# A change to a kernel

A Trainium2 kernel in raw Bass. Each change is traced through the code before it is run; then its result is given, and at the end why.

## The inputs

The reference program's inputs, by name, type and shape:

~~~text
x: float32 [1250, 512]
src: int32 [20000]
dst: int32 [20000]
edge_attr_4: float32 [20000, 4]
edge_attr_8: float32 [20000, 8]
L0_gnn_Wq: float32 [512, 512]
L0_gnn_Wk: float32 [512, 512]
L0_gnn_Wv: float32 [512, 512]
L0_gnn_Wo: float32 [512, 512]
L0_gnn_ln1_g: float32 [512]
L0_gnn_ln1_b: float32 [512]
L0_gnn_ln2_g: float32 [512]
L0_gnn_ln2_b: float32 [512]
L0_gnn_W1: float32 [512, 256]
L0_gnn_b1: float32 [256]
L0_gnn_W2: float32 [256, 512]
L0_gnn_b2: float32 [512]
L0_ffn_gate_w: float32 [8, 512]
L0_ffn_gate_b: float32 [8]
L0_ffn_w1: float32 [8, 512, 2048]
L0_ffn_b1: float32 [8, 2048]
L0_ffn_w2: float32 [8, 2048, 512]
L0_ffn_b2: float32 [8, 512]
L1_gnn_W_up0: float32 [128, 128]
L1_gnn_W_up1: float32 [128, 128]
L1_gnn_W_mlp1: float32 [8, 64]
L1_gnn_W_mlp2: float32 [64, 64]
L1_gnn_W_mlp3: float32 [64, 64]
L1_gnn_W_mlp4: float32 [64, 512]
L1_gnn_W_out0: float32 [256, 128]
L1_gnn_W_out1: float32 [256, 128]
L1_ffn_Wr_sp: float32 [512, 8]
L1_ffn_br_sp: float32 [8]
L1_ffn_Wr_fq: float32 [512, 8]
L1_ffn_br_fq: float32 [8]
L1_ffn_Ws1: float32 [512, 256]
L1_ffn_bs1: float32 [256]
L1_ffn_Ws2: float32 [256, 512]
L1_ffn_bs2: float32 [512]
L1_ffn_W1_sp: float32 [8, 512, 256]
L1_ffn_b1_sp: float32 [8, 256]
L1_ffn_W2_sp: float32 [8, 256, 512]
L1_ffn_b2_sp: float32 [8, 512]
L1_ffn_W1_fq: float32 [8, 512, 256]
L1_ffn_b1_fq: float32 [8, 256]
L1_ffn_W2_fq: float32 [8, 256, 512]
L1_ffn_b2_fq: float32 [8, 512]
~~~

## The kernel

This version passes the check below. Parts that the changes do not touch are left out, as marked.

~~~python
import math
from contextlib import ExitStack
import concourse.bass as bass
from concourse import mybir
F32 = mybir.dt.float32
F16 = mybir.dt.float16
F32R = mybir.dt.float32r
I32 = mybir.dt.int32
U32 = mybir.dt.uint32
ALU = mybir.AluOpType
ACT = mybir.ActivationFunctionType
X_AXIS = mybir.AxisListType.X
NODES, DIM, EDGES = 1250, 512, 20000
P = 125
TILES = NODES // P
KC = DIM // 128
HEADS, DK = 8, 64
LANES, EPP = 128, 1
HALFB, BLOCKS, REGIONS, REGION, CRING = 64, 2 * TILES, 4, 1024, 12
# ... lines 20 to 23 left out
BATCH = 16
# ... lines 25 to 34 left out
CHUNKS = [(0, 512), (512, 512), (1024, NODES - 1024)]
EXPERTS = 8
CAP0 = int(1.2 * NODES / EXPERTS)
ROWS0 = CAP0 + 1
SPLIT = 32
HALF0 = ROWS0 // 2
HALF0_PARTS = ((0, HALF0 // 16 * 16), (HALF0 // 16 * 16, HALF0))
TILE_PARTS = ((0, P // 8 * 8), (P // 8 * 8, P))
HID0 = 2048
MC0 = HID0 // 128
EXTRA = 8
WIDE_ROW = DIM + EXTRA
# ... lines 47 to 54 left out
        self.engine, self.done, self.n = engine, done, 0
# ... lines 56 to 59 left out
def gnn_moe_gnn_moe(nc, I, out):
# ... lines 61 to 65 left out
    def tile_in(stack):
        return lambda name, shape, dt=F32: stack.enter_context(nc.sbuf_tensor(fresh(name), shape, dt))
    def bank_in(stack):
        return lambda name, shape, dt=F32: stack.enter_context(nc.psum_tensor(fresh(name), shape, dt))
    finished = []
    def sems_in(stack):
        def allocate(*names):
            handles = [nc.alloc_semaphore(name=fresh(n)) for n in names]
            stack.callback(finished.extend, handles)
            return handles
        return allocate
# ... lines 77 to 82 left out
    def dram(name, shape, dt=F32):
        return nc.dram_tensor(name, shape, dt, kind="Internal").ap()
    rec_dram = dram("rec_dram", (SLOTS, REC))
# ... lines 86 to 93 stand in the diff
    with top:
        sb = tile_in(top)
        X128 = sb("X", [128, TILES, DIM])
        X = X128[0:P]
        FT = sb("FT", [128, KC, NODES])
        ident = sb("ident", [128, 128])
        ones = sb("ones", [128, 128])
        before = sb("before", [128, 128])
        earlier = sb("earlier", [128, 128])
# ... lines 103 to 107 left out
        def front(KT, V, turnI, spotI, endI):
            with ExitStack() as st:
# ... lines 110 to 116 left out
                stats_done, root_done, applied, turned, turned_moved = sems_in(st)(
                    "ln_stats", "ln_root", "ln_applied", "x_turned", "turned_moved")
                done, moved, upper_moved, v_moved = sems_in(st)(
# ... lines 120 to 131 left out
                base, grp = sb("base", [LANES, BLOCKS]), sb("grp", [LANES, BLOCKS])
# ... lines 133 to 146 left out
                stats, mv = sb("stats", [P, TILES, 6]), sb("mv", [P, TILES, 2])
# ... lines 148 to 152 left out
                jobs = [(which, j, c0, cn) for which in range(2) for j in range(KC) for c0, cn in CHUNKS]
# ... lines 154 to 159 left out
                with nc.Block() as block:
                    @block.sync
                    def _(sp):
# ... lines 163 to 176 left out
                        sp.dma_start(X[0:120], x_rows[0:120]).then_inc(x_in, 16)
                        sp.dma_start(X[120:P], x_rows[120:P]).then_inc(x_in, 16)
                        for i, name in enumerate(("L0_gnn_Wq", "L0_gnn_Wk", "L0_gnn_Wv")):
# ... lines 180 to 185 stand in the diff
                            zeros_in += fill_zeros(sp, target[NODES:NODES + 128, :], zeroed)
                        for j in range(KC):
                            sp.wait_ge(moved, (j + 1) * len(CHUNKS))
# ... lines 189 to 192 left out
                        sp.wait_ge(zeroed, zeros_in)
                    @block.gpsimd
                    def _(pool):
# ... lines 196 to 205 left out
                        nc.gpsimd.iota(numbers[:], pattern=[[1, GROUPS]], base=0, channel_multiplier=0,
                                       allow_small_or_imprecise_dtypes=True)
                        nc.gpsimd.iota(count[:], pattern=[[1, 128]], base=0, channel_multiplier=0,
                                       allow_small_or_imprecise_dtypes=True)
                        nc.gpsimd.iota(zeros[:, DIM + 4:WIDE_ROW], pattern=[[0, 4]], base=NODES, channel_multiplier=1,
                                       allow_small_or_imprecise_dtypes=True)
                        nc.gpsimd.memset(zeros[:, 0:DIM + 4], 0.0).then_inc(consts, 1)
                        pool.wait_ge(consts, 1)
                        nc.gpsimd.affine_select(out=before[:], in_=before[:], compare_op=ALU.is_ge, fill=1.0,
                                                base=0, pattern=[[-1, 128]], channel_multiplier=1)
                        nc.gpsimd.affine_select(out=ident[:], in_=ident[:], compare_op=ALU.not_equal, fill=1.0,
                                                base=0, pattern=[[-1, 128]], channel_multiplier=1)
                        nc.gpsimd.affine_select(out=earlier[:], in_=earlier[:], compare_op=ALU.is_ge, fill=1.0,
                                                base=0, pattern=[[1, 128]], channel_multiplier=-1).then_inc(consts, 1)
# ... lines 220 to 401 left out
                mv = sb("mv", [P, TILES, 2])
# ... lines 403 to 448 left out
        def turning(stack, src, dst, chunks, ready=None):
            chunks = chunks or [lambda t, k=k: src[:, t, 128 * k:128 * (k + 1)] for k in range(KC)]
            ps = bank_in(stack)("ps", [128, 4, 512])
            turned, moved = sems_in(stack)("turned", "moved")
# ... lines 453 to 622 left out
                S = sb("S", [P, 2, NODES])
# ... lines 624 to 685 left out
                        def step(r, par, h, earlier, after):
                            i = 2 * r + par
                            n = HEADS * i + h
                            if after >= 2:
                                pe.wait_ge(masked, n + 2)
                                ahead = (HEADS * par + h + 2) // HEADS
                                scores(ahead % 2, (h + 2) % HEADS, r + 1 + ahead // 2)
                            if earlier >= 2:
                                if h % 2 == 0:
                                    pe.wait_ge(copied, 2 * n)
                                if h == 2:
                                    pe.wait_ge(normed, i + 1)
                                values(par if h >= 2 else 1 - par, (h // 2 - 1) % PAIRS, h % 2)
                                if h == 1:
                                    spread_inverse(1 - par, i)
                            if after >= 1:
                                pe.wait_ge(copied, 2 * (n + 1))
                                pe.wait_ge(probs_ready, n + 2)
                                turn((h + 1) % HEADS)
# ... lines 705 to 747 left out
                        def step(r, par, h, earlier, after):
                            i = 2 * r + par
                            n = HEADS * i + h
                            if after >= 2:
                                dve.wait_ge(turned, 2 * (n + 1))
                                ahead = (HEADS * par + h + 2) // HEADS
                                mask(n + 2, ahead % 2, (h + 2) % HEADS, r + 1 + ahead // 2)
                            if h == 1 and earlier >= 2:
                                normalise(i - 1, 1 - par)
                            if after >= 1:
                                if earlier >= 3:
                                    dve.wait_ge(valued, pairs_before(r, par, h))
                                copy(n + 1, h + 1)
                            if h == 3 and i + 1 < TILES:
                                deepen(i + 1)
                            if h == HEADS - 1:
                                dve.wait_ge(probs_ready, n + 1)
                                nc.vector.reciprocal(rz[:], z[:, par, :]).then_inc(inverse, 1)
                                nc.vector.tensor_scalar(has[:], mx[:, par, h:h + 1], 1e20, None, ALU.is_lt).then_inc(inverse, 1)
                                dve.wait_ge(inverse, 3 * i + 2)
                                nc.vector.tensor_scalar(rz_wide[:], rz[:].unsqueeze(2).to_broadcast([P, HEADS, DK]),
                                                        has[:], None, ALU.mult).then_inc(inverse, 1)
# ... lines 770 to 792 left out
                        def step(r, par, h, earlier, after):
                            n = 2 * HEADS * r + HEADS * par + h
                            if h == 1 and earlier >= 2:
                                lift(2 * r + par - 1, 1 - par)
                            if after >= 2:
                                ahead = (HEADS * par + h + 2) // HEADS
                                exp(n + 2, ahead % 2, (h + 2) % HEADS)
                            if after >= 1:
                                if earlier >= 3:
                                    act.wait_ge(valued, pairs_before(r, par, h))
                                copy(n + 1, h + 1)
# ... lines 804 to 821 left out
                mixed, stats1, root1, steps, normed1 = sems_in(st)("mixed", "stats1", "root1", "steps", "normed1")
# ... lines 823 to 834 left out
                st6, mv = sb("st6", [P, 3, 6]), sb("mv", [P, 3, 2, 2])
# ... lines 836 to 1088 left out
        def edge_inputs(stack):
# ... lines 1090 to 1097 left out
            def load(sp):
# ... lines 1099 to 1108 left out
        def edge_layers(stack, inputs, banks):
# ... lines 1110 to 1113 left out
            stored = sems_in(stack)(*[f"hidden_stored{b}" for b in range(4)])
# ... lines 1115 to 1123 left out
            def on_pe(pe, step):
# ... lines 1125 to 1144 left out
            def on_act(act, step):
# ... lines 1146 to 1152 left out
                else:
                    if stage == 3 and batch >= 4:
                        act.wait_ge(stored[batch % 4], 16 * (batch // 4))
                    dst = (h1[:, x, 0:cols], h2[:, x, 0:cols], h3[:, batch % 4, 0:cols])[stage - 1]
                    nc.scalar.activation(dst, banks[x][:, 0:cols], ACT.Silu, scale=scales[stage - 1]).then_inc(out[x], 1)
            def store(sp, batch):
                cols = 64 * min(8, ETILES - 8 * batch)
                sp.wait_ge(out[batch % 2], 4 * (batch // 2) + 4)
                sp.dma_start(h3_dram[:, 512 * batch:512 * batch + cols], h3[:, batch % 4, 0:cols]).then_inc(stored[batch % 4], 16)
            def all_stored(sp):
# ... lines 1163 to 1169 stand in the diff
                    "place_steps", "nodes_numbered", "w8_ready", "turned", "first_out", "second_out", "compared", "ranked")
                upper_in, lower_in, unit_in, rows_in, owned, own_ready, bases_ready, slot_steps, sent = sems_in(st)(
                    "upper_in", "lower_in", "unit_in", "rows_in", "owned", "own_ready", "bases_ready", "slot_steps", "rows_sent")
                idxF = sb("idxF", [P, TILES, 2])
                oh = sb("oh", [P, 2, TILES, EXPERTS])
                w8, tmp, routed = (sb("w8", [P, TILES, EXPERTS]), sb("tmp", [P, TILES, EXPERTS]),
                                   sb("routed", [P, TILES, EXPERTS]))
# ... lines 1177 to 1187 stand in the diff
                ps = pb("ps", [128, 2, 2048])
                wide = [P, TILES, EXPERTS]
                OWN = 1280
                layer_pe, layer_act, store_hidden, all_stored = edge_layers(st, edges, [ps[:, x, 1536:2048] for x in range(2)])
                LAYERS = 8 * -(-ECHUNKS // 2)
                FIRST, SECOND = 8, 24
                with nc.Block() as block:
                    @block.sync
                    def _(sp):
# ... lines 1197 to 1203 stand in the diff
                        column = zeros[:SPLIT + EXPERTS, 0:1]
                        nc.gpsimd.tensor_copy(unit[:], column.to_broadcast([SPLIT + EXPERTS, EXPERTS]))
                        nc.gpsimd.tensor_copy(w8T[:], column.to_broadcast([SPLIT + EXPERTS, NODES])).then_inc(zeroed, 1)
# ... lines 1207 to 1213 stand in the diff
                            step(nc.gpsimd.tensor_tensor(mine, parts[:, t, :, 0], parts[:, t, :, 1], ALU.add))
                            step(nc.gpsimd.tensor_tensor(mine, mine, parts[:, t, :, 2], ALU.add))
                            step(nc.gpsimd.tensor_scalar(kept[:, t, :], mine, CAP0 - 0.5, None, ALU.is_lt))
                            step(nc.gpsimd.tensor_tensor(mine, mine, base[:, t, :], ALU.add))
# ... lines 1218 to 1220 left out
                            for c in range(2):
                                pool.indirect_dma_start(
                                    out=xin0, out_offset=bass.IndirectOffsetOnAxis(ap=slot_in[:, t, c:c + 1], axis=0),
                                    in_=N[:, t, :], in_offset=None).then_inc(sent, 16)
                        pool.wait_ge(sent, 16 * 2 * TILES)
# ... lines 1226 to 1232 stand in the diff
                        for c in range(2):
                            step(nc.vector.tensor_tensor(oh[:, c], e8, idxF[:, :, c:c + 1].to_broadcast(wide), ALU.is_equal))
                        step(nc.vector.tensor_tensor(routed[:], oh[:, 0], oh[:, 1], ALU.add))
                        step(nc.vector.tensor_scalar(routed[:], routed[:], -1.0, None, ALU.add))
                        step(nc.vector.tensor_tensor(w8[:], oh[:, 0], best[:, :, 0:1].to_broadcast(wide), ALU.mult))
# ... lines 1238 to 1240 left out
                        dve.sem_inc(w8_ready, 1)
                        dve.wait_ge(zeroed, 1)
                        for first in (0, SPLIT):
                            rows = slice(first, first + EXPERTS)
                            nc.vector.tensor_copy(unit[rows, :], ident[rows, rows]).then_inc(unit_in, 1)
                        dve.wait_ge(numbered, 1)
                        step(nc.vector.tensor_copy(nodeF[:], node[:]))
# ... lines 1248 to 1253 stand in the diff
                                                w8T[0:EXPERTS, :].bitcast(F32).rearrange("e (t n) -> e t n", n=P), ALU.subtract
                                                ).then_inc(lower_in, 1)
                        for c, copied in enumerate((first_out, second_out)):
# ... lines 1257 to 1263 left out
                        dve.sem_inc(own_ready, 1)
                        for n in range(2 * TILES):
# ... lines 1266 to 1269 left out
                            if t > 0:
                                nc.vector.tensor_scalar(junk[:, n % 2, 0:P * t], full[:, 0:P * t], mine, None, ALU.is_ge, ALU.add,
                                                        accum_out=parts[:, t, c, 0:1])
                            nc.vector.tensor_scalar(junk[:, n % 2, P * t:NODES], full[:, P * t:NODES], mine, None,
                                                    ALU.is_gt, ALU.add, accum_out=parts[:, t, c, 1:2])
# ... lines 1275 to 1287 stand in the diff
                            layer_pe(pe, step)
# ... lines 1289 to 1291 left out
                        for c in range(2):
# ... lines 1293 to 1296 left out
                            last.then_inc(turned, 1)
# ... lines 1298 to 1337 left out
        def fill_zeros(sp, target, zeroed):
            starts = range(0, target.shape[0], 128)
            for r in starts:
                m = min(128, target.shape[0] - r)
                sp.dma_start(target[r:r + m, :], zeros[:m, 0:target.shape[1]]).then_inc(zeroed, 16)
            return 16 * len(starts)
        def row_scatter(stack, src, slots, choices, target):
            (sent,) = sems_in(stack)("rows_sent")
            def program(pool):
                for t in range(TILES):
                    for c in range(choices):
                        pool.indirect_dma_start(
                            out=target, out_offset=bass.IndirectOffsetOnAxis(ap=slots[:, t, c:c + 1], axis=0),
                            in_=src[:, t, :], in_offset=None).then_inc(sent, 16)
                pool.wait_ge(sent, 16 * TILES * choices)
            return program
        def first_weights(stack):
            sb = tile_in(stack)
            W1, W2 = sb("W1_0", [128, KC, HID0]), sb("W2_0", [128, MC0, DIM])
            w1_loaded, w2_loaded, b_loaded = sems_in(stack)("w1_loaded0", "w2_loaded0", "b_loaded")
            b1raw, b2raw = sb("b1raw", [EXPERTS * MC0, 128]), sb("b2raw", [EXPERTS * KC, 128])
            def load(sp):
# ... lines 1360 to 1363 left out
            return (W1, W2, w1_loaded, w2_loaded, b1raw, b2raw, b_loaded), load
        def experts0(first):
            with ExitStack() as st:
                sb, pb = tile_in(st), bank_in(st)
# ... lines 1368 to 1384 stand in the diff
                hid = sb("hid", [128, MC0, ROWS0])
                hid_ps, y_ps, turn_ps = pb("hid_ps", [128, 4, 512]), pb("y_ps", [128, 2, 512]), pb("turn_ps", [128, 2, 512])
                with nc.Block() as block:
                    def load_rows(sp, e, b):
                        rows = xin0[bass.ds(e * ROWS0, ROWS0), :].rearrange("(c p) d -> p c d", p=HALF0)
                        for p0, p1 in HALF0_PARTS:
                            sp.dma_start(xe[b][p0:p1], rows[p0:p1]).then_inc(x_loaded[b], 16)
# ... lines 1392 to 1398 left out
                    def _(sp):
# ... lines 1400 to 1403 left out
                        with sp.Fori(0, EXPERTS // 2 - 1) as r:
# ... lines 1405 to 1435 stand in the diff
                        nc.tensor.transpose(y_ps[:, 0, 0:EXPERTS * MC0], b1raw[:], ident[:])
                        nc.tensor.transpose(y_ps[:, 1, 0:EXPERTS * KC], b2raw[:], ident[:EXPERTS * KC, :EXPERTS * KC]
                                            ).then_inc(b_turned, 1)
                        pe.wait_ge(b_ready, 2)
                        pe.sem_inc(back_moved, 2)
                        def turn(r, b):
                            e = 2 * r + b
                            pe.wait_ge(x_loaded[b], 32 * (r + 1))
                            for c in range(2):
                                if not (isinstance(r, int) and e == 0):
                                    pe.wait_ge(back_moved, 2 * (e - 1) + c + 1)
# ... lines 1447 to 1450 left out
                        def back(e, x_tiles):
                            pe.wait_ge(y_moved, KC * (e + 1))
# ... lines 1453 to 1494 left out
                    def _(act):
                        act.wait_ge(b_turned, 1)
                        nc.scalar.activation(b1T[:], y_ps[:, 0, 0:EXPERTS * MC0], ACT.Copy).then_inc(b_ready, 1)
                        nc.scalar.activation(b2T[:], y_ps[:, 1, 0:EXPERTS * KC], ACT.Copy).then_inc(b_ready, 1)
# ... lines 1499 to 1505 left out
                        def hidden(e):
                            for m in range(MC0):
                                act.wait_ge(hid_done, MC0 * e + m + 1)
                                nc.scalar.activation(hid[:, m, :], hid_ps[:, m % 4, 0:ROWS0], ACT.Gelu,
                                                     bias=b1T[:, bass.ds(e * MC0 + m, 1)]).then_inc(hid_moved, 1)
                        rows_in(0)
                        with act.Fori(0, EXPERTS - 1) as e:
                            hidden(e)
                            rows_in(e + 1)
# ... lines 1515 to 1565 stand in the diff
                def turn(t):
                    pe.wait_ge(normed, t + 1)
                    if t >= 1:
                        pe.wait_ge(moved, t)
# ... lines 1570 to 1572 left out
                    last.then_inc(turned, 1)
                def mix(t):
                    pe.wait_ge(moved, t + 1)
                    if t >= 2:
                        pe.wait_ge(rows_out, t - 1)
# ... lines 1578 to 1580 left out
                    last.then_inc(mixed, 1)
                pe.wait_ge(wup_in, 32)
# ... lines 1583 to 1587 left out
            def on_act(act):
# ... lines 1589 to 1603 left out
                def lift(t):
                    act.wait_ge(mixed, t + 1)
                    nc.scalar.activation(out_rows[:, t, :], up_ps[t % 2][:P, :], ACT.Copy, scale=1.0 / math.sqrt(MUL)).then_inc(rows_out, 1)
# ... lines 1607 to 1616 left out
            def on_dve(dve, between):
                step = Chain(dve, steps)
                def scale(t):
                    dve.wait_ge(root_done, t + 1)
# ... lines 1621 to 1644 stand in the diff
            LOOPS = (len(SIZES) - 1) // 2
            OHY, SUMS, LAG = 4, 4, 2
            with ExitStack() as st:
# ... lines 1648 to 1651 left out
                arrived = sems_in(st)(*[f"rows_arrived{t}" for t in range(BATCH)])
                h3_in = sems_in(st)("hidden_in0", "hidden_in1")
                (w_loaded, w_scaled, cleared, local, weighed, products, summed, taken, idx_ready, numbered, one_hots, weighted,
                 tick) = sems_in(st)(
# ... lines 1656 to 1661 left out
                idx = sb("idx", [128, 2, BATCH], I32)
                rows = sb("rows", [128, BATCH, DIM])
                lane = sb("lane", [128, HALFB])
                oh, ohy = sb("oh", [128, 2, BATCH, HALFB]), sb("ohy", [128, OHY, 4, HALFB])
# ... lines 1666 to 1672 stand in the diff
                        for par in range(2):
                            body(2 * r + par, par, BATCH)
# ... lines 1675 to 1679 left out
                    return SIZES[g + 1] if g + 1 < len(SIZES) else 0
                with nc.Block() as block:
# ... lines 1682 to 1688 stand in the diff
                        for c in range(ECHUNKS):
                            if c == 2:
                                store_rows(sp)
# ... lines 1692 to 1695 left out
                    @block.gpsimd
                    def _(pool):
# ... lines 1698 to 1704 stand in the diff
                            nc.gpsimd.tensor_copy(idx[:, par, 0:tiles], srcI[:, bass.ds(BATCH * g, tiles)]).then_inc(idx_ready, 1)
                            pool.wait_ge(idx_ready, g + 2)
                            pool.sem_inc(tick, 1)
                            for t in range(tiles):
                                pool.wait_ge(products, BATCH * g + t + 1)
                                pool.sem_inc(tick, 1)
                                pool.indirect_dma_start(
                                    out=rows[:, t, :], out_offset=None, in_=up_dram,
                                    in_offset=bass.IndirectOffsetOnAxis(ap=idx[:, par, t:t + 1], axis=0)
                                ).then_inc(arrived[t], 16)
                        rounds(pool, gather)
                    @block.tensor
                    def _(pe):
# ... lines 1718 to 1726 left out
                        def sum_tile(t):
                            first, last_of = t % EPP == 0, t % EPP == EPP - 1
# ... lines 1729 to 1795 left out
                        def between(t):
                            if t < 2:
                                first = CLEARED_BY_DVE + 2 * t
                                nc.vector.memset(MSG[:, first:first + 2, :], 0.0).then_inc(cleared, 1)
                            elif t == LATE:
                                dve.wait_ge(recs_loaded, 16)
                                nc.vector.tensor_copy(srcI[:], RECS[:, :, 0]).then_inc(idx_ready, 1)
                                nc.vector.memset(local_dst[:, GROUPS:, :], -1.0)
                                nc.vector.tensor_tensor(local_dst[:, 0:GROUPS], RECS[:, :, 1].rearrange("p (g t) -> p g t", t=EPP),
                                                        low[:].unsqueeze(2).to_broadcast([128, GROUPS, EPP]), ALU.subtract
                                                        ).then_inc(local, 1)
                            elif t == LATE + 1:
                                dve.wait_ge(w_loaded, 32)
                                nc.vector.tensor_scalar(W4[:], W4[:], SILU_2MOM / math.sqrt(EHID), None, ALU.mult).then_inc(w_scaled, 1)
                                dve.wait_ge(w_scaled, 1)
                                nc.vector.tensor_scalar(W4[:, 384:512], W4[:, 384:512], 1 / math.sqrt(3), None, ALU.mult
                                                        ).then_inc(w_scaled, 1)
                            elif t == LATE + 2:
                                dve.wait_ge(numbered, 1)
                                dve.wait_ge(local, 1)
                                mark(0, 0, BATCH)
# ... lines 1817 to 1861 left out
                st6, mv = sb("st6", [P, TILES, 6]), sb("mv", [P, TILES, 2])
# ... lines 1863 to 2148 left out
        def bank_weights(stack, bank, up=None):
# ... lines 2150 to 2160 left out
        def tile_biases(stack, expertI):
            RING = 5
# ... lines 2163 to 2180 left out
        def experts1(expertI, first, space, N_rows, slots_of_second, biases, shared_stored, result):
            KEPT, FETCHED = 4, 5
            RING, (b1_in, b1B, load_b1), (b2_in, b2B, load_b2) = biases
            FC = FF1 // 128
            N = 2 * TT1
            with ExitStack() as st:
# ... lines 2187 to 2211 left out
                with nc.Block() as block:
# ... lines 2213 to 2249 left out
                        def fetch(n):
                            pool.wait_ge(ids_in, n + 1)
                            if n == 0:
                                pool.wait_ge(shared_stored, 32 * TILES)
                            if n == TT1:
                                for u in range(FETCHED):
                                    pool.wait_ge(sent_on[u], 16 * len(range(u, TT1, FETCHED)))
                            if n >= FETCHED:
                                pool.wait_ge(sent_on[n % FETCHED], 16 * (n // FETCHED))
                            pool.indirect_dma_start(
                                out=got[n % FETCHED], out_offset=None, in_=(x_shared, x_first)[n // TT1],
                                in_offset=bass.IndirectOffsetOnAxis(ap=nodeI[:, n:n + 1], axis=0)).then_inc(arrived[n % FETCHED], 16)
# ... lines 2262 to 2329 left out
                    def _(act):
                        def x_back(n):
# ... lines 2332 to 2350 left out
                    def _(dve):
                        def weigh(n):
# ... lines 2353 to 2355 left out
                            rows = got[n % FETCHED]
                            nc.vector.scalar_tensor_tensor(out=rows, in0=ye[n % KEPT], scalar=gate[:, n:n + 1], in1=rows,
                                                           op0=ALU.mult, op1=ALU.add).then_inc(weighed, 1)
                        for s in range(N + 4):
# ... lines 2360 to 2370 left out
                            if 2 <= s < N + 2:
# ... lines 2372 to 2376 left out
                                nc.vector.tensor_tensor(ye[n % KEPT], y_ps[:, n % 2, :], b2B[n % RING][:], ALU.add
                                                        ).then_inc(y_moved, 1)
# ... lines 2379 to 2382 left out
        with ExitStack() as attention:
            sb1 = tile_in(attention)
# ... lines 2385 to 2388 left out
            LA = sb1("LA", [P, TILES, NODES])
            QS, tiles_scored, q_split, stage, split = query_tiles(attention)
            count_edges(LA, stage, split, turnI, spotI, endI)
            attend(KT, V, LA, FT, QS, tiles_scored, q_split, stage, split)
# ... lines 2393 to 2412 stand in the diff
                top_of, slots = sb2("top_of", [P, 2 * TILES]), sb2("slots", [128, 2 * TILES], I32)
                expertI = sb2("expertI", [P, 2 * TT1], I32)
                biases, load_first_biases = tile_biases(ffn, expertI)
                space = MSG[:].rearrange("p b n -> p (b n)")
                N = space[:P, 0:TILES * WIDE_ROW].rearrange("p (t n) -> p t n", n=WIDE_ROW)
# ... lines 2418 to 2441 left out
~~~

## The check

Each version is built for the chip and then run in the instruction-level simulator with its race detector on. The run must end, and the outputs must be finite and agree with the reference within bounds. A version can fail by a data race, a semaphore race, a deadlock, NaN or inf, wrong values, a read of memory that it has not written, or a refusal by the build. The simulator fills memory that was never written with NaN and refuses most reads of bytes that still belong to an earlier tile.

## Change 1, to the kernel above

~~~diff
--- before.py
+++ after.py
@@ -86,8 +86,8 @@
     h3_dram = dram("h3_dram", (128, 512 * ECHUNKS))
     q_dram = dram("q_dram", (DK, HEADS, NODES))
     up_dram = dram("up_dram", (NODES, DIM))
-    xin0 = dram("xin0", (EXPERTS * ROWS0 + 2 * NODES, DIM))
-    yout0 = dram("yout0", (EXPERTS * ROWS0, DIM))
+    xin0 = dram("xin0", (EXPERTS * ROWS0 + 2 * NODES, WIDE_ROW))
+    x_dense = dram("x_dense", (NODES + 128, DIM))
     xin1 = {b: dram("xin1_" + b, (ROWS1, WIDE_ROW)) for b in BANKS}
     x_shared = dram("x_shared", (NODES + 128, DIM))
     x_first = dram("x_first", (NODES + 128, DIM))
@@ -180,6 +180,7 @@
                             sp.dma_start(W[i][:], I[name].rearrange("(k p) n -> p k n", p=128)).then_inc(w_in[i], 16)
                         sp.wait_ge(consts, 1)
                         zeros_in = fill_zeros(sp, xin0, zeroed)
+                        zeros_in += fill_zeros(sp, x_dense[NODES:NODES + 128, :], zeroed)
                         for bank in BANKS:
                             zeros_in += fill_zeros(sp, xin1[bank], zeroed)
                         for target in (x_shared, x_first):
@@ -1163,7 +1164,7 @@
                 for b in range(4):
                     sp.wait_ge(stored[b], 16 * len(range(b, ECHUNKS, 4)))
             return on_pe, on_act, store, all_stored
-        def place_choices(N, best, bestI, weight, slot_in, slot_out, sync_work, edges):
+        def place_choices(N, best, bestI, slot_in, sync_work, edges):
             with ExitStack() as st:
                 sb, pb = tile_in(st), bank_in(st)
                 steps, numbered, w8_ready, turned, first_out, second_out, compared, ranked = sems_in(st)(
@@ -1177,11 +1178,10 @@
                 w8T = sb("w8T", [SPLIT + EXPERTS, NODES], F32R)
                 ohT = sb("ohT", [SPLIT + EXPERTS, 2, NODES], F32R)
                 unit = sb("unit", [SPLIT + EXPERTS, EXPERTS], F32R)
-                (zeroed,) = sems_in(st)("zeroed")
+                zeroed, tagged, x_stored = sems_in(st)("zeroed", "rows_tagged", "x_stored")
                 junk, same = sb("junk", [P, 2, NODES]), sb("same", [P, 2, P])
                 own = sb("own", [P, TILES, 2])
                 parts = sb("parts", [P, TILES, 2, 3])
-                rank, keep = sb("rank", [P, TILES, 2]), sb("keep", [P, TILES, 2])
                 base, node, nodeF = (sb("base", [P, TILES, 2]), sb("node", [P, TILES, 2], I32),
                                      sb("nodeF", [P, TILES, 2]))
                 place, kept = sb("place", [P, TILES, 2]), sb("kept", [P, TILES, 2])
@@ -1197,7 +1197,11 @@
                         sync_work(sp)
                         for b in range(ECHUNKS):
                             store_hidden(sp, b)
+                            if b < TILES:
+                                for p0, p1 in TILE_PARTS:
+                                    sp.dma_start(x_dense[P * b + p0:P * b + p1, :], X[p0:p1, b, :]).then_inc(x_stored, 16)
                         all_stored(sp)
+                        sp.wait_ge(x_stored, 32 * TILES)
                     @block.gpsimd
                     def _(pool):
                         step = Chain(pool, slot_steps)
@@ -1207,7 +1211,10 @@
                         nc.gpsimd.tensor_copy(ohT[:], column.unsqueeze(2).to_broadcast([SPLIT + EXPERTS, 2, NODES])).then_inc(zeroed, 1)
                         nc.gpsimd.iota(node[:], pattern=[[P, TILES], [NODES, 2]], base=EXPERTS * ROWS0,
                                        channel_multiplier=1).then_inc(numbered, 1)
+                        nc.gpsimd.iota(N[:, :, DIM + 4:WIDE_ROW], pattern=[[P, TILES], [0, 4]], base=0, channel_multiplier=1,
+                                       allow_small_or_imprecise_dtypes=True).then_inc(tagged, 1)
                         pool.wait_ge(bases_ready, 1)
+                        pool.wait_ge(tagged, 3)
                         for t in range(TILES):
                             pool.wait_ge(ranked, 2 * (t + 1))
                             mine = place[:, t, :]
@@ -1226,7 +1233,6 @@
                     @block.vector
                     def _(dve):
                         step = Chain(dve, steps)
-                        nc.vector.memset(slot_out[:], 0)
                         step(nc.vector.memset(parts[:], 0.0))
                         step(nc.vector.tensor_copy(idxF[:], bestI[:, :, 0:2]))
                         e8 = count[:P, 0:EXPERTS].unsqueeze(1).to_broadcast(wide)
@@ -1248,6 +1254,8 @@
                         step(nc.vector.scalar_tensor_tensor(out=base[:], in0=idxF[:], scalar=float(ROWS0), in1=nodeF[:],
                                                             op0=ALU.mult, op1=ALU.subtract))
                         dve.sem_inc(bases_ready, 1)
+                        nc.vector.tensor_copy(N[:, :, DIM:DIM + 2], best[:, :, 0:2]).then_inc(tagged, 1)
+                        nc.vector.tensor_copy(N[:, :, DIM + 2:DIM + 4], idxF[:]).then_inc(tagged, 1)
                         dve.wait_ge(upper_in, 1)
                         nc.vector.tensor_tensor(w8T[SPLIT:SPLIT + EXPERTS, :].rearrange("e (t n) -> e t n", n=P),
                                                 ps[:EXPERTS, 0, 0:128 * TILES].rearrange("e (t n) -> e t n", n=128)[:, :, 0:P],
@@ -1275,13 +1283,6 @@
                             nc.vector.scalar_tensor_tensor(out=same[:, n % 2, :], in0=full[:, P * t:P * (t + 1)], scalar=mine,
                                                            in1=earlier[:P, :P], op0=ALU.is_equal, op1=ALU.mult,
                                                            accum_out=parts[:, t, c, 2:3]).then_inc(ranked, 1)
-                        dve.wait_ge(ranked, 2 * TILES)
-                        step(nc.vector.tensor_reduce(rank[:], parts[:], X_AXIS, ALU.add))
-                        step(nc.vector.tensor_scalar(keep[:], rank[:], CAP0 - 0.5, None, ALU.is_lt))
-                        step(nc.vector.scalar_tensor_tensor(out=rank[:], in0=idxF[:], scalar=float(ROWS0), in1=rank[:],
-                                                            op0=ALU.mult, op1=ALU.add))
-                        step(nc.vector.tensor_tensor(slot_out[:P], rank[:], keep[:], ALU.mult))
-                        step(nc.vector.tensor_tensor(weight[:], best[:, :, 0:2], keep[:], ALU.mult))
                     @block.tensor
                     def _(pe):
                         for step in range(0, FIRST):
@@ -1368,17 +1369,18 @@
                 x_loaded = sems_in(st)("x_loaded0", "x_loaded1")
                 w1_loaded = [first[2], *sems_in(st)("w1_loaded1")]
                 w2_loaded = [first[3], *sems_in(st)("w2_loaded1")]
-                stored = sems_in(st)("stored0", "stored1")
-                (last_stored,) = sems_in(st)("last_stored")
+                (landed,) = sems_in(st)("rows_landed")
                 (b_turned, b_ready, x_turned, x_moved, hid_done, hid_moved, y_done, y_moved, back_done,
-                 back_moved, y_free, tick) = sems_in(st)(
+                 back_moved, matched, noted, tick) = sems_in(st)(
                     "b_turned", "b_ready", "x_turned", "x_moved", "hid_done", "hid_moved", "y_done",
-                    "y_moved", "back_done", "back_moved", "y_free", "tick")
+                    "y_moved", "back_done", "back_moved", "choices_matched", "rows_noted", "tick")
                 W1 = [first[0], sb("W1_1", [128, KC, HID0])]
                 W2 = [first[1], sb("W2_1", [128, MC0, DIM])]
                 b1raw, b2raw, b_loaded = first[4:]
                 b1T, b2T = sb("b1T", [128, EXPERTS * MC0]), sb("b2T", [128, EXPERTS * KC])
-                xe = [sb(f"xe{i}", [HALF0, 2, DIM]) for i in range(2)]
+                xe = [sb(f"xe{i}", [HALF0, 2, WIDE_ROW]) for i in range(2)]
+                match, weight = sb("match", [HALF0, 2, EXPERTS, 2]), sb("weight", [HALF0, EXPERTS, 2])
+                nodeI = sb("nodeI", [HALF0, EXPERTS, 2], I32)
                 ye = [sb(f"ye{i}", [HALF0, 2, DIM]) for i in range(2)]
                 flat = FT[:].rearrange("p k n -> p (k n)")
                 xT, yT = (flat[:, KC * ROWS0 * i:KC * ROWS0 * (i + 1)].rearrange("p (k n) -> p k n", k=KC) for i in range(2))
@@ -1405,31 +1407,26 @@
                             for b in range(2):
                                 sp.wait_ge(hid_done, MC0 * (2 * r + b + 1))
                                 sp.sem_inc(tick, 1)
+                                sp.wait_ge(noted, 2 * (2 * r + b + 1))
+                                sp.sem_inc(tick, 1)
                                 load_rows(sp, 2 * r + 2 + b, b)
                                 load_first(sp, 2 * r + 2 + b, b)
                                 sp.wait_ge(y_done, KC * (2 * r + b + 1))
                                 sp.sem_inc(tick, 1)
                                 load_second(sp, 2 * r + 2 + b, b)
-                        last = EXPERTS - 1
-                        for c in range(2):
-                            sp.wait_ge(back_moved, 2 * last + c + 3)
-                            first = last * ROWS0 + HALF0 * c
-                            for p0, p1 in HALF0_PARTS:
-                                sp.dma_start(yout0[first + p0:first + p1, :], ye[last % 2][p0:p1, c, :]).then_inc(last_stored, 16)
-                        sp.wait_ge(last_stored, 64)
                     @block.gpsimd
                     def _(pool):
-                        def store(r, b):
-                            pool.wait_ge(back_moved, 2 * (2 * r + b + 1) + 2)
-                            pool.sem_inc(tick, 1)
-                            rows = yout0[bass.ds((2 * r + b) * ROWS0, ROWS0), :].rearrange("(c p) d -> p c d", p=HALF0)
-                            pool.dma_start(rows, ye[b][:]).then_inc(stored[b], 16)
-                            pool.wait_ge(stored[b], 16 * (r + 1))
-                            pool.sem_inc(y_free, 1)
-                        with pool.Fori(0, EXPERTS // 2 - 1) as r:
-                            for b in range(2):
-                                store(r, b)
-                        store(EXPERTS // 2 - 1, 0)
+                        for e in range(EXPERTS):
+                            b = e % 2
+                            pool.wait_ge(noted, 2 * (e + 1))
+                            for c in range(2):
+                                pool.wait_ge(back_moved, 2 * e + c + 3)
+                                if e + c >= 1:
+                                    pool.wait_ge(landed, 16 * (2 * e + c))
+                                pool.indirect_dma_start(
+                                    out=x_dense, out_offset=bass.IndirectOffsetOnAxis(ap=nodeI[:, e, c:c + 1], axis=0),
+                                    in_=ye[b][:, c, :], in_offset=None, compute_op=ALU.add).then_inc(landed, 16)
+                        pool.wait_ge(landed, 32 * EXPERTS)
                     @block.tensor
                     def _(pe):
                         pe.wait_ge(b_loaded, 32)
@@ -1515,51 +1512,53 @@
                         hidden(EXPERTS - 1)
                     @block.vector
                     def _(dve):
-                        dve.sem_inc(y_free, 2)
                         dve.wait_ge(b_ready, 2)
-                        with dve.Fori(0, EXPERTS // 2) as r:
-                            for b in range(2):
-                                e = 2 * r + b
-                                for d in range(KC):
-                                    dve.wait_ge(y_done, KC * e + d + 1)
-                                    nc.vector.tensor_scalar(yT[:, d, :], y_ps[:, d % 2, 0:ROWS0], b2T[:, bass.ds(e * KC + d, 1)],
-                                                            None, ALU.add).then_inc(y_moved, 1)
-                                dve.wait_ge(y_free, e + 1)
-                                for c in range(2):
-                                    dve.wait_ge(back_done, 2 * e + c + 1)
-                                    nc.vector.tensor_copy(ye[b][:, c, :], turn_ps[:HALF0, c, :]).then_inc(back_moved, 1)
-        def send_rows(stack, picks, turn_ps, up_ps):
-            RING = 8
+                        for e in range(EXPERTS):
+                            r, b = divmod(e, 2)
+                            dve.wait_ge(x_loaded[b], 32 * (r + 1))
+                            nc.vector.tensor_copy(nodeI[:, e, :], xe[b][:, :, DIM + 4]).then_inc(noted, 1)
+                            for c in range(2):
+                                nc.vector.scalar_tensor_tensor(out=match[:, c, e, :], in0=xe[b][:, :, DIM + 2 + c], scalar=float(e),
+                                                               in1=xe[b][:, :, DIM + c], op0=ALU.is_equal, op1=ALU.mult
+                                                               ).then_inc(matched, 1)
+                            dve.wait_ge(matched, 2 * (e + 1))
+                            nc.vector.tensor_tensor(weight[:, e, :], match[:, 0, e, :], match[:, 1, e, :], ALU.add).then_inc(noted, 1)
+                            for d in range(KC):
+                                dve.wait_ge(y_done, KC * e + d + 1)
+                                nc.vector.tensor_scalar(yT[:, d, :], y_ps[:, d % 2, 0:ROWS0], b2T[:, e * KC + d:e * KC + d + 1],
+                                                        None, ALU.add).then_inc(y_moved, 1)
+                            dve.wait_ge(noted, 2 * (e + 1))
+                            if e >= 2:
+                                dve.wait_ge(landed, 32 * (e - 1))
+                            for c in range(2):
+                                dve.wait_ge(back_done, 2 * e + c + 1)
+                                nc.vector.tensor_scalar(ye[b][:, c, :], turn_ps[:HALF0, c, :], weight[:, e, c:c + 1], None, ALU.mult
+                                                        ).then_inc(back_moved, 1)
+        def send_rows(stack, turn_ps, up_ps):
             sb = tile_in(stack)
-            arrived = sems_in(stack)(*[f"expert_rows{i}" for i in range(RING)])
-            (wup_in, added, stats_done, root_done, steps, scaled, normed, turned, moved, mixed, rows_out, stored) = sems_in(stack)(
-                "wup_in", "added", "ln_stats", "ln_root", "ln_steps", "ln_scaled", "normed", "turned", "turned_moved",
+            x_back = sems_in(stack)(*[f"x_back{t}" for t in range(TILES)])
+            (wup_in, stats_done, root_done, steps, scaled, normed, turned, moved, mixed, rows_out, stored) = sems_in(stack)(
+                "wup_in", "ln_stats", "ln_root", "ln_steps", "ln_scaled", "normed", "turned", "turned_moved",
                 "mixed", "rows_out", "rows_stored")
             W = sb("Wup", [128, 2, MUL])
-            got = sb("got", [128, RING, DIM])
             st6, mv = sb("st6", [P, TILES, 6]), sb("mv", [P, TILES, 2])
             root, rstd, shift = sb("root", [P, TILES]), sb("rstd", [P, TILES]), sb("shift", [P, TILES])
             N, NT = sb("Nup", [P, 2, DIM]), sb("NTup", [128, 2, 4, P])
             out_rows = sb("out_rows", [P, TILES, DIM])
-            jobs = [(t, *pick) for t in range(TILES) for pick in picks]
-            per_tile = len(picks)
             def load(sp):
+                for t in range(TILES):
+                    if t == 2:
+                        load_mixer(sp)
+                    for p0, p1 in TILE_PARTS:
+                        sp.dma_start(X[p0:p1, t, :], x_dense[P * t + p0:P * t + p1, :]).then_inc(x_back[t], 16)
+            def load_mixer(sp):
                 sp.dma_start(W[:, 0, :], I["L1_gnn_W_up0"]).then_inc(wup_in, 16)
                 sp.dma_start(W[:, 1, :], I["L1_gnn_W_up1"]).then_inc(wup_in, 16)
-            def first_added(sp):
-                sp.wait_ge(added, per_tile)
             def store(sp):
                 for t in range(TILES):
                     sp.wait_ge(rows_out, t + 1)
                     for p0, p1 in TILE_PARTS:
                         sp.dma_start(up_dram[P * t + p0:P * t + p1, :], out_rows[p0:p1, t, :]).then_inc(stored, 16)
-            def fetch(pool):
-                for n, (t, source, slots, _) in enumerate(jobs):
-                    if n >= RING:
-                        pool.wait_ge(added, n - RING + 1)
-                    pool.indirect_dma_start(
-                        out=got[:, n % RING, :], out_offset=None, in_=source,
-                        in_offset=bass.IndirectOffsetOnAxis(ap=slots(t), axis=0)).then_inc(arrived[n % RING], 16)
             def all_stored(engine):
                 engine.wait_ge(stored, 32 * TILES)
             def on_pe(pe):
@@ -1621,24 +1620,18 @@
                     step(nc.vector.reciprocal(rstd[:, t:t + 1], root[:, t:t + 1]))
                     nc.vector.scalar_tensor_tensor(out=shift[:, t:t + 1], in0=mv[:, t, 0:1], scalar=-1.0,
                                                    in1=rstd[:, t:t + 1], op0=ALU.mult, op1=ALU.mult).then_inc(scaled, 1)
-                for n, (t, _, _, weight) in enumerate(jobs):
-                    dve.wait_ge(arrived[n % RING], 16 * (n // RING + 1))
-                    if n >= 1:
-                        dve.wait_ge(added, n)
-                    nc.vector.scalar_tensor_tensor(out=X[:, t, :], in0=got[:P, n % RING, :], scalar=weight(t),
-                                                   in1=X[:, t, :], op0=ALU.mult, op1=ALU.add).then_inc(added, 1)
-                    if n % per_tile == 0 and t >= 1:
+                for t in range(TILES):
+                    dve.wait_ge(x_back[t], 32)
+                    step(nc.vector.bn_stats(st6[:, t, :], X[:, t, :]))
+                    nc.vector.bn_aggr(mv[:, t, :], st6[:, t, :]).then_inc(stats_done, 1)
+                    if t >= 1:
                         scale(t - 1)
-                    if n % per_tile == per_tile - 1:
-                        dve.wait_ge(added, n + 1)
-                        step(nc.vector.bn_stats(st6[:, t, :], X[:, t, :]))
-                        nc.vector.bn_aggr(mv[:, t, :], st6[:, t, :]).then_inc(stats_done, 1)
-                        between(t)
+                    between(t)
                 scale(TILES - 1)
             def all_out(engine):
                 engine.wait_ge(rows_out, TILES)
-            return load, first_added, store, fetch, all_stored, on_pe, on_act, on_dve, all_out
-        def messages(MSG, picks):
+            return load, store, all_stored, on_pe, on_act, on_dve, all_out
+        def messages(MSG):
             BATCH = 8
             FULL, REST = ETILES // BATCH, ETILES % BATCH
             SIZES = [BATCH] * FULL + [REST] * (REST > 0)
@@ -1666,7 +1659,7 @@
                 prod = sb("prod", [128, SUMS, 8, MUL])
                 blocks_of = sb("blocks_of", [128, GROUPS + LAG], I32)
                 acc, w_ps = pb("acc", [128, SUMS, 512]), pb("w_ps", [128, 4, 512])
-                load_mix, first_added, store_rows, fetch_rows, rows_stored, mix_on_pe, mix_on_act, mix_on_dve, mixed_out = send_rows(st, picks, w_ps[:, 2, :], (w_ps[:, 1, :], w_ps[:, 3, :]))
+                load_mix, store_rows, rows_stored, mix_on_pe, mix_on_act, mix_on_dve, mixed_out = send_rows(st, w_ps[:, 2, :], (w_ps[:, 1, :], w_ps[:, 3, :]))
                 CLEARED_BY_DVE, LATE = 4, 4
                 def rounds(engine, body):
                     with engine.Fori(0, LOOPS) as r:
@@ -1682,7 +1675,6 @@
                     @block.sync
                     def _(sp):
                         load_mix(sp)
-                        first_added(sp)
                         sp.dma_start(RECS[:], rec_dram.rearrange("(p c) w -> p c w", p=128)).then_inc(recs_loaded, 16)
                         for half in range(2):
                             sp.dma_start(W4[EHID * half:EHID * (half + 1), :], I["L1_gnn_W_mlp4"]).then_inc(w_loaded, 16)
@@ -1698,7 +1690,6 @@
                         nc.gpsimd.iota(lane[:], pattern=[[1, HALFB]], base=0, channel_multiplier=0,
                                        allow_small_or_imprecise_dtypes=True).then_inc(numbered, 1)
                         pool.sem_inc(products, BATCH)
-                        fetch_rows(pool)
                         pool.wait_ge(idx_ready, 1)
                         rows_stored(pool)
                         def gather(g, par, tiles):
@@ -2393,20 +2384,19 @@
         with ExitStack() as moe:
             sb1 = tile_in(moe)
             best, bestI = sb1("best", [P, TILES, 8]), sb1("bestI", [P, TILES, 8], U32)
-            weight = sb1("weight", [P, TILES, 2])
-            slot_in, slot_out = sb1("slot_in", [P, TILES, 2], I32), sb1("slot_out", [128, TILES, 2], I32)
+            slot_in = sb1("slot_in", [P, TILES, 2], I32)
             with ExitStack() as first:
                 weights_of_first, load_first_weights = first_weights(first)
                 with ExitStack() as routing:
                     sb2 = tile_in(routing)
-                    N, probs = sb2("N", [P, TILES, DIM]), sb2("probs", [P, TILES, EXPERTS])
+                    N, probs = sb2("N", [P, TILES, WIDE_ROW]), sb2("probs", [P, TILES, EXPERTS])
                     edges, load_edges, clear_edges = edge_inputs(routing)
-                    dense(N, probs, best, bestI, load_edges, clear_edges)
-                    place_choices(N, best, bestI, weight, slot_in, slot_out, load_first_weights, edges)
+                    dense(N[:, :, 0:DIM], probs, best, bestI, load_edges, clear_edges)
+                    place_choices(N, best, bestI, slot_in, load_first_weights, edges)
                 experts0(weights_of_first)
             recycle()
             MSG = sb1("MSG", [128, BLOCKS, DIM])
-            messages(MSG, [(yout0, lambda t, c=c: slot_out[:, t, c:c + 1], lambda t, c=c: weight[:, t, c:c + 1]) for c in range(2)])
+            messages(MSG)
             with ExitStack() as ffn:
                 sb2 = tile_in(ffn)
                 first_bank, load_first_bank = bank_weights(ffn, BANKS[0])
~~~

### Trace

1. The hunks, in order.
- DRAM: `xin0` rows widen to 520; `yout0` goes; `x_dense` (1378, 512) is new.
- `front`: zero fill of `x_dense[1250:1378]` on `zeroed`.
- `place_choices`: loses `weight`, `slot_out`, `rank`, `keep`; gains `tagged`, `x_stored`.
- Sync stores `X` to `x_dense`. Pool writes node numbers into `N[..., 516:520]`. DVE writes `N[..., 512:516]`.
- `experts0`: `landed`, `matched`, `noted` replace `stored`, `last_stored`, `y_free`; `xe` widens; `match`, `weight`, `nodeI` are new.
- Sync waits on `noted`. Pool scatter-adds `ye` into `x_dense`. The DVE loop is unrolled and weighs the rows.
- `send_rows`: `got`, `added`, `fetch` go; `X` is reloaded on `x_back[t]`.
- `messages`: `first_added` and `fetch_rows` go.
- Top level: `N` widens; `dense` gets `N[:, :, 0:DIM]`.

2. Constants. CAP0 = 187, ROWS0 = 188, HALF0 = 94, HALF0_PARTS = (0,80), (80,94), TILE_PARTS = (0,120), (120,125). `load_rows` gives 2 × 16 = 32 per expert, which matches `32 * (r + 1)`.

3. Filler rows. `fill_zeros` copies `zeros[:m, 0:target.shape[1]]`, now 520 columns for `xin0`. Columns 0:516 are 0 and columns 516:520 hold 1250 + partition. An unfilled row R carries node 1250 + R % 128, expert ids 0 and weights 0. For expert 0 the match is 1 × 0 = 0. The index range 1250..1377 lies inside `x_dense`, and those rows are zeroed. `zeros_in` includes the new fill, so the final wait covers it.

4. Duplicate scatter indices? The Trainium skill, DMA: Bandwidth & Descriptors, states that indices must be unique within one scatter. One DMA covers 94 consecutive rows of `xin0`, so filler values R % 128 are distinct. Real rows carry nodes below 1250, and a node's two choices name different experts. Dropped choices sit beyond row 1504 and are never loaded. Indices are unique.

5. Tags on `N`. `tagged` receives 1 from the iota and 2 from DVE, and Pool waits for 3 before any scatter. The three column ranges are disjoint. The copy from `idxF` follows `step`-chained instructions; the body of `Chain` is left out. The scatter row `N[:, t, :]` has 520 columns, as `xin0` does.

6. Stores to `x_dense`. `ETILES` and `ECHUNKS` are left out. `h3_dram` holds 512 columns per chunk at 64 per tile, so 20000 edges need about 20 chunks, above TILES = 10. Ten tiles × 32 = 320 = `32 * TILES`. No printed line of that block writes `X`. The removed `dve.wait_ge(ranked, 2 * TILES)` guarded only the removed reads; Pool still waits `ranked` up to 20.

7. Reuse of `xe[b]`. Sync reloads for expert e + 2 after `hid_done >= 16(e+1)` and `noted >= 2(e+1)`. Both increments of expert e come from DVE in order. The second follows `matched >= 2(e+1)`, so all three reads of `xe` are complete. Can DVE read stale rows? It waits `x_loaded[b] >= 32(r+1)`, and the next load cannot issue before `noted`. For e = 0 the value is 32, for e = 3 it is 64, for e = 7 it is 128. `match`, `weight` and `nodeI` are indexed by e and never overwritten.

8. `back_moved` values. PE adds 2 first; the DVE increment for (e, c) brings it to 2e + c + 3, the value Pool waits for. Pool's first wait is for 3. DVE's first increment needs `back_done >= 1`, which PE gives after its own `sem_inc`. Only one history reaches each value.

9. Accumulating DMAs. The same skill page warns that an accumulate beside another access of the same bytes loses data unless the earlier DMA's semaphore is awaited. DMA number k = 2e + c waits `landed >= 16k` for k ≥ 1. For (0,1) that is 16, for (3,0) 96, for (7,1) 240. One DMA is in flight at a time, and the final wait is 256. The accumulate issues from GpSimd, the queue the page requires. Whether the builder takes `compute_op` on `indirect_dma_start` is not printed.

10. Reuse of `ye[b]`. The removed `y_free` is replaced by `landed >= 32(e-1)`. For e = 2 this is 32, both DMAs of expert 0; for e = 7 it is 192, through expert 5. The read of `weight[:, e, c]` follows `noted >= 2(e+1)`. The operand has one PSUM tensor input and an SBUF pointer scalar, and an fp32 SBUF output, all from partition 0.

11. A cycle? DVE for expert e needs `x_loaded`, which needs `noted` and `hid_done` of e − 2, both earlier. PE's `turn(e)` needs `back_moved >= 2(e-1)+c+1`, the DVE increments of e − 2. Pool for e − 2 needs those increments, `noted` of e − 2 and `landed` of its own earlier DMAs. Each of these edges points backwards. The PSUM waits on `y_ps` and `turn_ps` keep their counts.

12. Values. Row p, half c of `xe` is `xin0` row 188e + 94c + p, the layout the old store used for `ye`. `match[:, c, e, :]` spans both halves for choice c, and `weight[:, e, :]` is indexed by half. `x_dense[node]` becomes X plus weight × expert output for kept choices. The old `slot_out` was 188·expert + rank; Pool's placement uses `base` = 188·expert − nodeF, the same family of slots.

13. `messages`, removed waits. Pool's `fetch_rows` carried waits on `added`. Pool's iota of `lane` and its later waits on `idx_ready` and `stored` remain. Sync lost `first_added`, which delayed the loads of `RECS` and `W4` until DVE had added a tile. Did that wait order anything? It ordered those loads after DVE's first instructions of the block. `between` touches `RECS` after `recs_loaded` and `W4` after `w_loaded >= 32`, so their readers carry their own waits. Lines 1692 to 1704 are partly left out.

14. `X` reload. Each tile has its own semaphore, with 2 × 16 = 32. `bn_stats` follows `x_back[t]`. ACT reads `X[:, t]` in left-out lines; `scaled` and `stats_done` descend from the DVE wait. `scale(t - 1)` waits `root_done >= t` after `stats_done` has reached t + 1, so it can be met. `load_mixer` runs at t == 2 and gives `wup_in` 32. The reload follows the end of the `experts0` block, where Pool waited for 256.

15. Neighbours in `on_dve`. `scale` ends in an unchained write of `shift`, followed by `between(t)` on other buffers. `bn_aggr` writes `mv[:, t]` while `scale(t - 1)` reads `mv[:, t-1]`, whose write is ordered through `root_done`. In `place_choices`, `step(memset(parts))` is now first. The bytes are disjoint throughout.

16. Space. `N` grows by 320 bytes per partition, `xe` by 128, and the new small tiles by under 300. `got` frees 16 KiB. Growth of this size likely breaks no limit.

17. Weighing. No fault is certain. The riskiest new access is the accumulating scatter into `x_dense`, closed by `pool.wait_ge(landed, 16 * (2 * e + c))` and by the unique filler indices. Behind it rank a refusal of the scatter form and an ordering in left-out lines. The forecast is that the version passes.

Verdict before the run: it passes the check (chance of passing: 70 in 100).

### Result

The version passed the check.

## Why change 1 passed

A near version failed with a data race:

~~~text
RaceCondition: Single-core race (core 0)
READ(x_dense) without proper synchronization with prior op WRITE(x_dense) that updates rows_landed0 to 16, but this READ only waited on rows_landed0 >= 0. Both are SDMA packets (numbered per (queue, engine) ring, over the whole run, in the order their producers registered them): prior is packet #177 on SWDGE queue 0 (qPoolDynamic) engine 4; current is packet #178 on SWDGE queue 0 (qPoolDynamic) engine 7: different SDMA engines of one queue, and nothing but a waited semaphore orders packets across engines. Remedy: wait the earlier DMA's semaphore before issuing the later one, or keep every pack [cut]
[cut]
~~~

From that version to this one:

~~~diff
--- before.py
+++ after.py
@@ -1370,5 +1370,5 @@
                 w1_loaded = [first[2], *sems_in(st)("w1_loaded1")]
                 w2_loaded = [first[3], *sems_in(st)("w2_loaded1")]
-                landed = sems_in(st)("rows_landed0", "rows_landed1")
+                (landed,) = sems_in(st)("rows_landed")
                 (b_turned, b_ready, x_turned, x_moved, hid_done, hid_moved, y_done, y_moved, back_done,
                  back_moved, matched, noted, tick) = sems_in(st)(
@@ -1420,12 +1420,12 @@
                             b = e % 2
                             pool.wait_ge(noted, 2 * (e + 1))
-                            if e >= 1:
-                                pool.wait_ge(landed[1 - b], 32 * ((e - 1) // 2 + 1))
                             for c in range(2):
                                 pool.wait_ge(back_moved, 2 * e + c + 3)
+                                if e + c >= 1:
+                                    pool.wait_ge(landed, 16 * (2 * e + c))
                                 pool.indirect_dma_start(
                                     out=x_dense, out_offset=bass.IndirectOffsetOnAxis(ap=nodeI[:, e, c:c + 1], axis=0),
-                                    in_=ye[b][:, c, :], in_offset=None, compute_op=ALU.add).then_inc(landed[b], 16)
-                        pool.wait_ge(landed[(EXPERTS - 1) % 2], 32 * (EXPERTS // 2))
+                                    in_=ye[b][:, c, :], in_offset=None, compute_op=ALU.add).then_inc(landed, 16)
+                        pool.wait_ge(landed, 32 * EXPERTS)
                     @block.tensor
                     def _(pe):
@@ -1530,5 +1530,5 @@
                             dve.wait_ge(noted, 2 * (e + 1))
                             if e >= 2:
-                                dve.wait_ge(landed[b], 32 * r)
+                                dve.wait_ge(landed, 32 * (e - 1))
                             for c in range(2):
                                 dve.wait_ge(back_done, 2 * e + c + 1)
~~~

The exposed place is the new accumulating scatter into `x_dense`. The rule is on the Trainium skill page DMA: Bandwidth & Descriptors: an accumulating DMA reads its destination and writes it later, so beside an earlier DMA's access of the same bytes it must wait on that DMA's semaphore, and a shared queue is no substitute. The message names the same wait as a remedy, for packets on different SDMA engines of one queue.

Here `pool.wait_ge(landed, 16 * (2 * e + c))` holds DMA number 2e + c until all earlier ones have landed: 16 for (0,1), 240 for (7,1), 256 at the end.

The near version waited once per expert, `pool.wait_ge(landed[1 - b], ...)` under `if e >= 1`, so the two halves of one expert could be in flight together. The message has a read that waited for `rows_landed0 >= 0` after a write that raises it to 16, which is expert 0, halves c = 0 and c = 1: only the first DMA on `landed[0]` raises it to 16, and expert 1 already waits for 32 there.

The halves can name the same row. Filler rows carry 1250 + R % 128, and an expert spans 188 rows, so rows R and R + 128 share an index when both are unfilled, one in each half; that needs an expert with fewer than 60 filled rows. The printed part of the message names no rows, so whether these were the bytes it reported is not shown. Those shared rows are never read back, since `load` reads `x_dense` below row 1250, so harm on the chip is not shown (not run).

The trace in hindsight. Step 9 decided it, with the skill rule and the values 16, 96, 240 and 256, which recount correctly. Step 4 covered uniqueness within one DMA and did not note that filler indices can repeat across an expert's two halves, a possible overlap in the near version. The pass settles the doubt on `compute_op` with `indirect_dma_start`. Steps 5, 13 and 14 rested on left-out lines (`Chain`, parts of `messages`, ACT's reads of `X`), and step 6 guessed `ECHUNKS` to be at least 10; the run ended, so `x_stored` reached 320. Step 11 took PE's waits for `back` on trust.

To carry over. When a change adds accumulating DMAs that can touch the same bytes of one DRAM tensor, check that each one waits for the full count of the one before it, including two issued in the same loop trip. Check also whether filler indices repeat between those DMAs.
